# A change to a kernel

A Trainium2 kernel in raw Bass. Each change is traced through the code before it is run; then its result is given, and at the end why.

## The inputs

The reference program's inputs, by name, type and shape:

~~~text
x: float32 [32, 128, 128]
ctx_512: float32 [32, 128, 64]
L0_attn_w_qkv: float32 [384, 128]
L0_attn_w_out: float32 [128, 128]
L0_attn_b_out: float32 [128]
L0_attn_proj: float32 [8, 16, 128]
L0_xattn_Wq: float32 [128, 128]
L0_xattn_bq: float32 [128]
L0_xattn_Wk: float32 [64, 128]
L0_xattn_bk: float32 [128]
L0_xattn_Wv: float32 [64, 128]
L0_xattn_bv: float32 [128]
L0_xattn_Wo: float32 [128, 128]
L0_xattn_bo: float32 [128]
L0_ffn_Wr: float32 [128, 32]
L0_ffn_br: float32 [32]
L0_ffn_Wg_s: float32 [128, 64]
L0_ffn_bg_s: float32 [64]
L0_ffn_Wu_s: float32 [128, 64]
L0_ffn_bu_s: float32 [64]
L0_ffn_Wd_s: float32 [64, 128]
L0_ffn_bd_s: float32 [128]
L0_ffn_Wg: float32 [32, 128, 64]
L0_ffn_bg: float32 [32, 64]
L0_ffn_Wu: float32 [32, 128, 64]
L0_ffn_bu: float32 [32, 64]
L0_ffn_Wd: float32 [32, 64, 128]
L0_ffn_bd: float32 [32, 128]
~~~

## The kernel

This version passes the check below. Parts that the changes do not touch are left out, as marked.

~~~python
from contextlib import ExitStack
import concourse.bass as bass
from concourse import mybir
F32 = mybir.dt.float32
F32R = mybir.dt.float32r
ALU = mybir.AluOpType
ACT = mybir.ActivationFunctionType
AX = mybir.AxisListType
P = 128
D = 128
EPS = 1e-5
TPG = 4
# ... lines 13 to 27 left out
def ds(i, n):
    return bass.ds(i, n)
def decoder_layer(nc, x_in, ctx_in, w_qkv, w_out, b_out, proj, Wq, bq, Wk, bk, Wv, bv, Wo, bo,
                  Wr, br, Wg_s, bg_s, Wu_s, bu_s, Wd_s, bd_s, Wg, bg, Wu, bu, Wd, bd, out, phases=3):
    NT = x_in.shape[0] * x_in.shape[1] // P
    G = NT // TPG
# ... lines 34 to 37 left out
    with ExitStack() as ctx:
        def sb(name, shape, dt=F32):
            return ctx.enter_context(nc.sbuf_tensor(name, shape, dt))
        def sem(name):
            return ctx.enter_context(nc.semaphore(name))
        bank = [ctx.enter_context(nc.psum_tensor(f"bank{i}", [P, 512], F32)) for i in range(8)]
        tbank = bank[7]
        X = sb("X", [P, NT, D])
# ... lines 46 to 49 left out
        mv = sb("mv", [P, TPG, 2])
        veps = sb("veps", [P, TPG])
        rstd = sb("rstd", [P, TPG])
        xn = sb("xn", [P, TPG, D])
# ... lines 54 to 64 left out
        CL = sb("CL", [P, 2 * AH, NF], F32R)
# ... lines 66 to 128 left out
        lg = sb("lg", [P, TPG, E])
        sig = sb("sig", [P, TPG, E])
        zap = sb("zap", [P, TPG, E])
        wsel = sb("wsel", [P, TPG, E])
        wfull = sb("wfull", [P, TPG, E])
        top8 = sb("top8", [P, TPG, 8])
        wsum = sb("wsum", [P, TPG])
        winv = sb("winv", [P, TPG])
        WS = KS[0][:, :].rearrange("p (t c) -> p t c", c=P)
        WT = CS
        silu = [part(i) for i in range(2)]
        upm = [part(2 + i) for i in range(2)]
        hid = [part(4 + i) for i in range(3)]
        HH = [HM[0][:, :], HM[1][:, :], WQS[0][:, :, :, :, :].rearrange("p g j t d -> p (g j t d)")]
        HL = [KS[1][:, :], HC[:, :], WQS[1][:, :, :, :, :].rearrange("p g j t d -> p (g j t d)")]
        YS = part(7)
        OST = [part(8 + i).rearrange("p (b d) -> p b d", d=D) for i in range(2)]
        ld_w = sem("ld_w")
        ld_x0 = sem("ld_x0")
        ld_x = sem("ld_x")
        c_pool = sem("c_pool")
        c_wT = sem("c_wT")
        c_hi = sem("c_hi")
        c_lo = sem("c_lo")
# ... lines 153 to 158 stand in the diff
        xt_lo_ok = sem("xt_lo_ok")
        a_feat = sem("a_feat")
        a_exp = sem("a_exp")
        a_mink = sem("a_mink")
        a_neg = sem("a_neg")
        a_phi = sem("a_phi")
        a_score = sem("a_score")
        a_mask = sem("a_mask")
        a_o = sem("a_o")
        a_os = sem("a_os")
        a_vp = sem("a_vp")
        a_v1 = sem("a_v1")
        a_ot = sem("a_ot")
        a_den = sem("a_den")
        a_rden = sem("a_rden")
        a_norm = sem("a_norm")
        a_ontp = sem("a_ontp")
        a_ont = sem("a_ont")
        a_proj = sem("a_proj")
        a_xb = sem("a_xb")
        a_x1 = sem("a_x1")
        ld_c = [sem(f"ld_c{i}") for i in range(2)]
        ld_b = sem("ld_b")
        s_pool = sem("s_pool")
# ... lines 183 to 188 left out
        b_split = sem("b_split")
# ... lines 190 to 212 left out
        s_zero = sem("s_zero")
# ... lines 214 to 255 left out
        def some(g):
            return not isinstance(g, int) or 0 <= g < G
        def later(g):
            return not isinstance(g, int) or 0 < g <= G
        def steps(step):
            def body(g, par):
                for gi in range(XG):
                    step(g, gi, par)
            return body
        def needed(count):
            return not isinstance(count, int) or count > 0
# ... lines 267 to 274 left out
        def is_first(g):
            return isinstance(g, int) and g == 0
        def is_last(g):
            return isinstance(g, int) and g == G - 1
        @block.sync
        def _(sp):
            sp.dma_start(X[:, 0:TPG, :], x_tiles[:, 0:TPG, :]).then_inc(ld_x0, 16)
# ... lines 282 to 286 left out
            sp.dma_start(X[:, TPG:NT, :], x_tiles[:, TPG:NT, :]).then_inc(ld_x, 16)
# ... lines 288 to 324 left out
            def load_ctx(g, par):
                for i in range(2):
                    sp.dma_start(ctxr[par][:, :, i, :], ctx_tiles[:, ds(g * TPG, TPG), :]).then_inc(ld_c[par], 16)
            load_ctx(0, 0)
            def xattn(g, par):
                for gi in range(XG):
# ... lines 331 to 335 left out
                    if some(g1):
                        if not (isinstance(q1, int) and q1 < 0):
# ... lines 338 to 344 left out
            def store(g, par):
                sp.wait_ge(f_o, g + 1)
                sp.dma_start(out_tiles[:, ds(g * TPG, TPG), :], OST[par]).then_inc(st_y[par], 16)
            if phases > 2:
                walk(sp, store)
                for i in range(2):
                    sp.wait_ge(st_y[i], G * 8)
            if phases == 2:
                sp.wait_ge(b_x2, G)
                sp.dma_start(out_tiles, X[:, :, :]).then_inc(st_out, 16)
                sp.wait_ge(st_out, 16)
            if phases == 1:
                sp.wait_ge(a_x1, G)
                sp.dma_start(out_tiles, X[:, :, :]).then_inc(st_out, 16)
                sp.wait_ge(st_out, 16)
        @block.gpsimd
        def _(pool):
            pool.memset(ident[:, :], 0.0).then_inc(c_pool, 1)
            pool.wait_ge(c_pool, 1)
            pool.affine_select(out=ident[:, :], in_=ident[:, :], compare_op=ALU.not_equal, fill=1.0,
                               base=0, pattern=[[-1, P]], channel_multiplier=1).then_inc(c_pool, 1)
            pool.memset(neg_half[:, :], -0.5).then_inc(c_pool, 1)
            pool.memset(eps_b[:, :], EPS).then_inc(c_pool, 1)
            pool.memset(blockmask[:, :], 0.0).then_inc(c_pool, 1)
            for j in range(P // BLK):
                pool.wait_ge(c_pool, 5 + j)
                pool.memset(blockmask[j * BLK:(j + 1) * BLK, j * BLK:(j + 1) * BLK], 1.0).then_inc(c_pool, 1)
            pool.wait_ge(c_pool, 9)
# ... lines 373 to 388 stand in the diff
                        split_experts(0, GATE)
            def residual_bias(g):
                if not is_first(g):
                    pool.wait_ge(a_x1, g)
                pool.tensor_tensor(xb[:, :, :], X[:, ds(g * TPG, TPG), :],
                                   bout_b[:, :].unsqueeze(1).to_broadcast([P, TPG, D]),
                                   ALU.add).then_inc(a_xb, 1)
            pool.wait_ge(ld_w, 5 * 16)
            pool.wait_ge(ld_x, 16)
            pool.memset(bqs[:, :], 0.0).then_inc(s_pool, 1)
            pool.memset(bks[:, :], 0.0).then_inc(s_pool, 1)
            pool.memset(lo_c[:, :], 0.0).then_inc(s_pool, 1)
            pool.wait_ge(s_pool, 3)
            pool.memset(lo_c[CW:P, :], 1.0).then_inc(s_pool, 1)
            pool.wait_ge(s_pool, 4)
            for i in range(2):
                pool.memset(V2[i][:, :, :, :], 0.0).then_inc(s_pool, 1)
                pool.wait_ge(s_pool, 5 + 3 * i)
                for half in range(2):
                    pool.memset(V2[i][:, half::2, :, 16 * half + XHD:16 * half + XHD + 1], 1.0).then_inc(s_pool, 1)
            for i in range(2):
                pool.memset(WQS[i][:, :, :, 3, :].bitcast(F32), 0.0).then_inc(s_pool, 1)
                pool.memset(WKS[i][:, :, :, 3, :].bitcast(F32), 0.0).then_inc(s_pool, 1)
            pool.wait_ge(s_pool, SPOOL)
# ... lines 413 to 416 left out
            pool.wait_ge(f_zero, 3)
            pool.wait_ge(c_wT, 5)
            pool.memset(raw[:, :, NP, FI:P], 0.0).then_inc(f_zero, 1)
            pool.wait_ge(f_zero, 4)
            def split_experts(i, dst):
                pool.wait_ge(ld_raw, 4 * 16)
                pool.wait_ge(f_zero, 4)
                pool.tensor_copy(dst[0][:, :, :], raw[:, i]).then_inc(f_pool, 1)
                pool.wait_ge(f_pool, 2 * i + 1)
                pool.tensor_tensor(dst[1][:, :, :], raw[:, i], dst[0][:, :, :].bitcast(F32),
                                   ALU.subtract).then_inc(f_pool, 1)
            for i in range(2):
                pool.memset(KB[i].bitcast(F32), 0.0).then_inc(s_zero, 1)
            walk(pool, attn)
            residual_bias(G - 1)
            def residual_bias_x(g):
                if is_first(g):
                    pool.wait_ge(a_x1, G)
                else:
                    pool.wait_ge(b_x2, g)
                pool.tensor_tensor(xb[:, :, :], X[:, ds(g * TPG, TPG), :],
                                   bo_b[:, :].unsqueeze(1).to_broadcast([P, TPG, D]),
                                   ALU.add).then_inc(b_xb, 1)
            def xattn(g, par):
# ... lines 441 to 447 stand in the diff
                    pool.wait_ge(b_kb[0], 8 * G)
                    pool.wait_ge(b_kb[1], 8 * G)
                    pool.memset(WS[:, :, 2 * E:P].bitcast(F32), 0.0).then_inc(f_zero, 1)
            if phases > 1:
                pool.wait_ge(ld_b, LDB)
                pool.wait_ge(a_score, G * AH)
                for i in range(2, 4):
                    pool.memset(KB[i].bitcast(F32), 0.0).then_inc(s_zero, 1)
                xattn(-1, 1)
                walk(pool, xattn)
                xattn(G, 0)
            def hid_lo(g, u):
                pool.wait_ge(f_hh, g * NU + u + 1)
                if needed(slot_user(g, u)):
                    pool.wait_ge(f_d, slot_user(g, u))
                pool.tensor_tensor(HL[u % 3], hid[u % 3], HH[u % 3].bitcast(F32), ALU.subtract).then_inc(f_hl, 1)
            def experts(g, par):
# ... lines 465 to 471 stand in the diff
                    src = hi[:, :, :] if hi is CH else hi[:, :]
                    dst = lo[:, :, :] if hi is CH else lo[:, :]
                    pool.tensor_tensor(dst, raw_w, src.bitcast(F32), ALU.subtract).then_inc(f_wd[1], 1)
                walk(pool, experts)
        @block.scalar
        def _(act):
            def xt_hi(n, par):
                act.wait_ge(xt_full, n + 1)
                act.activation(XTH[par][:, :], tbank[:, :], ACT.Copy).then_inc(xt_hi_ok, 1)
            act.wait_ge(c_wT, 1)
            act.activation(WVH[:, :], bank[6][:, 0:D], ACT.Copy).then_inc(c_hi, 1)
            act.activation(WOT[:, :], bank[6][:, D:2 * D], ACT.Copy).then_inc(c_hi, 1)
            for i, q in enumerate(FOLDS):
                if i == 2:
                    xt_hi(0, 0)
                act.wait_ge(c_wT, i + 2)
                act.activation(CH[:, 4 * q:4 * q + 4, :], bank[i][:, :].rearrange("p (h f) -> p h f", f=NF),
                               ACT.Copy).then_inc(c_hi, 1)
            def drain_outputs(g):
                act.wait_ge(a_o, g * AH + AH)
                for r in range(2):
                    act.activation(OS[r][:, :, :], bank[5 + r][:, :].rearrange("p (b s) -> p b s", s=P),
                                   ACT.Copy).then_inc(a_os, 1)
            def ont_copy(g):
# ... lines 496 to 545 left out
                act.wait_ge(b_st, q * 4 + b + 1)
                act.activation(PT[gi][:, b, :, :], bank[5 + b % 2][:, :].rearrange("p (j q) -> p j q", q=P),
                               ACT.Exp, scale=float(XHD) ** -0.5).then_inc(b_exp, 1)
            def step(g, gi, par):
                if True:
                    g1, _, _, q1 = after(g, gi, par, 1)
                    g3, gi3, _, q3 = after(g, gi, par, 3)
                    q0 = g * XG + gi
                    if gi == 0 and some(g - 1):
                        drain_outputs_x(g - 1, 0)
                    if gi == 2 and some(g - 1):
                        drain_outputs_x(g - 1, 1)
                    if some(g3):
                        hi_part(0, q3, gi3)
                    if some(g):
                        exp_scores(q0, gi, 0)
                    if some(g1) and not (isinstance(q1, int) and q1 < 0):
                        act.wait_ge(b_mtp, q1 + 1)
                        if needed(q1 - 1):
                            act.wait_ge(b_mq, (q1 - 1) * 32)
                        act.activation(MT[(gi + 1) % 2][:, :], bank[1][0:32, 0:P], ACT.Copy).then_inc(b_mt, 1)
                    if gi == 0 and some(g + 1):
                        ctx_hi(g + 1)
                    if gi == 3 and some(g - 1):
                        ont_copy_x(g - 1)
                    if some(g):
                        exp_scores(q0, gi, 1)
                    if some(g3):
                        if isinstance(g, int) and g < 0:
                            act.wait_ge(s_zero, gi3 + 1)
                        if needed(q3 * 4 - 12):
                            act.wait_ge(b_st, q3 * 4 - 12)
                        act.wait_ge(b_split, q3 * 2 + 1)
                        to, frm = head_copy(gi3, 0)
                        act.activation(to, frm, ACT.Copy).then_inc(b_kb[0], 1)
                        hi_part(1, q3, gi3)
                    if some(g):
                        exp_scores(q0, gi, 2)
                    if some(g3):
                        to, frm = head_copy(gi3, 1)
                        act.activation(to, frm, ACT.Copy).then_inc(b_kb[0], 1)
                    if some(g):
                        exp_scores(q0, gi, 3)
                    if gi == 0 and later(g + 1):
                        xt_hi(g + 1 + G, 1 - par)
            if phases > 1:
                act.wait_ge(s_dve, SDVE)
                act.wait_ge(s_pool, SPOOL)
                act.wait_ge(f_pool, 2)
                ctx_hi(0)
                drain_outputs(G - 1)
                step(-1, 1, 1)
                step(-1, 2, 1)
                ont_copy(G - 1)
                step(-1, 3, 1)
                walk(act, steps(step))
            def sigmoids(g):
                act.wait_ge(r_lg, g + 1)
                act.activation(sig[:, :, :], lg[:, :, :], ACT.Sigmoid).then_inc(r_sig, 1)
            def weights_copy(g, par):
# ... lines 606 to 618 left out
            def experts(g, par):
                for u in range(NU):
# ... lines 621 to 631 left out
                    if not is_last(g):
                        if u == 6:
                            xt_hi(g + 1 + 2 * G, 1 - par)
                        if u == 9:
                            sigmoids(g + 1)
                        if u == 16:
                            weights_copy(g + 1, 1 - par)
            if phases > 2:
                step(G, 0, 0)
                act.wait_ge(f_prep, FPREP)
                sigmoids(0)
                act.wait_ge(ld_f, LDF)
                act.wait_ge(f_zero, 3)
                act.wait_ge(b_st, G * 16)
                act.activation(CH[:, :, :], WD[:, 0:NP, :], ACT.Copy).then_inc(f_wd[0], 1)
                act.activation(WDS[0][:, :], WD[:, NP, :], ACT.Copy).then_inc(f_wd[0], 1)
                step(G, 1, 0)
                step(G, 2, 0)
                weights_copy(0, 0)
                walk(act, experts)
                hid_hi(G - 1, NP)
                drain_sum(G - 1)
        @block.vector
        def _(dve):
            def ln_moments(n, g):
                for t in range(TPG):
                    dve.bn_stats(stats[:, t, :], X[:, ds(g * TPG + t, 1), :])
# ... lines 659 to 676 stand in the diff
                if i == 2:
                    xt_lo(0, 0)
                dve.wait_ge(c_hi, i + 3)
                dve.tensor_tensor(CL[:, 4 * q:4 * q + 4, :],
                                  bank[i][:, :].rearrange("p (h f) -> p h f", f=NF),
                                  CH[:, 4 * q:4 * q + 4, :].bitcast(F32), ALU.subtract).then_inc(c_lo, 1)
            def mask_scores(gh, par):
                dve.wait_ge(a_score, gh)
                dve.tensor_tensor(AM[par][:, :, :], bank[4][:, :].rearrange("p (b s) -> p b s", s=P),
                                  blockmask[:, :].unsqueeze(1).to_broadcast([P, TPG, P]),
                                  ALU.mult).then_inc(a_mask, 1)
            def normalise(g, r):
                ot = tbank[:, :].rearrange("p (b j c) -> p b j c", b=TPG, c=32)
                dve.wait_ge(a_ot, g * 2 + r + 1)
                dve.tensor_scalar(den[:, :, 0:4], ot[:, :, :, AHD], DEN_EPS, None, ALU.add).then_inc(a_den, 1)
                dve.wait_ge(a_den, g * 2 + r + 1)
                dve.reciprocal(rden[:, :, 0:4], den[:, :, 0:4]).then_inc(a_rden, 1)
                dve.wait_ge(a_rden, g * 2 + r + 1)
                dve.tensor_tensor(ON[:, :, r * 64:r * 64 + 64].rearrange("p b (j c) -> p b j c", c=AHD),
                                  ot[:, :, :, 0:AHD],
                                  rden[:, :, 0:4].unsqueeze(3).to_broadcast([P, TPG, 4, AHD]),
                                  ALU.mult).then_inc(a_norm, 1)
            def residual(g):
                dve.wait_ge(a_proj, g + 1)
                dve.wait_ge(a_xb, g + 1)
                dve.tensor_tensor(X[:, ds(g * TPG, TPG), :], tbank[:, :].rearrange("p (b d) -> p b d", d=D),
                                  xb[:, :, :], ALU.add).then_inc(a_x1, 1)
            def attn(g, par):
                for h in range(AH):
                    gh = g * AH + h
                    dve.wait_ge(a_exp, gh * 2 + 1)
                    ek = expf[(2 * h) % 4]
                    eq = expf[(2 * h + 1) % 4]
                    dve.tensor_scalar(ek[:, :], ek[:, :], 1.0, None, ALU.min).then_inc(a_mink, 1)
                    dve.wait_ge(a_mink, gh + 1)
                    dve.scalar_tensor_tensor(out=phiK[h % 2][:, :], in0=bank[(2 * h) % 4][:, :], scalar=1.0,
                                             in1=ek[:, :], op0=ALU.add, op1=ALU.max).then_inc(a_phi, 1)
                    if not (is_first(g) and h == 0):
                        mask_scores(gh, (h + 1) % 2)
                    dve.wait_ge(a_exp, gh * 2 + 2)
                    dve.scalar_tensor_tensor(out=phiQ[h % 2][:, :], in0=bank[(2 * h + 1) % 4][:, :], scalar=0.0,
                                             in1=eq[:, :], op0=ALU.max, op1=ALU.add).then_inc(a_phi, 1)
                    if h == 5 and is_first(g):
                        stack_weights()
                    if h == 2 and not is_first(g):
                        normalise(g - 1, 0)
                    if h == 3 and not is_first(g):
# ... lines 724 to 731 stand in the diff
                        small_weights()
                    if h == 7 and not is_first(g):
                        residual(g - 1)
            def small_weights():
                dve.wait_ge(ld_f, LDF)
                dve.tensor_copy(WR[0][:, :], wr_sb[:, :]).then_inc(f_prep, 1)
                dve.tensor_copy(BD[0][:, :], bd_rows[:, :]).then_inc(f_prep, 1)
                dve.wait_ge(f_prep, 2)
                dve.tensor_tensor(WR[1][:, :], wr_sb[:, :], WR[0][:, :].bitcast(F32), ALU.subtract).then_inc(f_prep, 1)
                dve.tensor_tensor(BD[1][:, :], bd_rows[:, :], BD[0][:, :].bitcast(F32), ALU.subtract).then_inc(f_prep, 1)
                dve.wait_ge(f_bt, 1)
                dve.tensor_copy(BT[:, :], tbank[:, 0:64]).then_inc(f_prep, 1)
            def stack_weights():
                cnt = [0]
                def done(ins):
                    cnt[0] += 1
                    ins.then_inc(s_dve, 1)
                dve.wait_ge(ld_b, LDB)
                dve.wait_ge(s_pool, SPOOL)
                for i, w in enumerate((wqx, wkx)):
                    done(dve.tensor_copy(wx_hi[:, i, :], w[:, :]))
                done(dve.tensor_copy(WVX[0][:, :], wvx[:, :]))
                dve.wait_ge(s_dve, 3)
                for i, w in enumerate((wqx, wkx)):
                    done(dve.tensor_tensor(wx_lo[:, i, :], w[:, :], wx_hi[:, i, :].bitcast(F32), ALU.subtract))
                done(dve.tensor_tensor(WVX[1][:, :], wvx[:, :], WVX[0][:, :].bitcast(F32), ALU.subtract))
# ... lines 758 to 770 left out
                done(dve.tensor_scalar(bqm[:, :], bqs[:, :], lo_q[:, 0:1], None, ALU.mult))
                done(dve.tensor_scalar(bkm[:, :], bks[:, :], lo_k[:, 0:1], None, ALU.mult))
# ... lines 773 to 777 left out
            def ctx_lo(g, par):
                dve.wait_ge(b_cm, g + 1)
                dve.tensor_tensor(CS[par][:, :], tbank[:, :], HC[:, :].bitcast(F32), ALU.subtract).then_inc(b_cs, 1)
            def normalise_x(g, r):
# ... lines 782 to 785 left out
                dve.tensor_tensor(ON[:, :, r * 64:r * 64 + 64].rearrange("p b (c d) -> p b c d", d=XHD),
                                  ot[:, :, :, 0:XHD],
                                  rden[:, :, :].unsqueeze(3).to_broadcast([P, TPG, 8, XHD]),
                                  ALU.mult).then_inc(b_norm, 1)
            def residual_x(g):
                dve.wait_ge(b_proj, g + 1)
                dve.wait_ge(b_xb, g + 1)
                dve.tensor_tensor(X[:, ds(g * TPG, TPG), :], tbank[:, :].rearrange("p (b d) -> p b d", d=D),
                                  xb[:, :, :], ALU.add).then_inc(b_x2, 1)
            def split(f, q, gi):
# ... lines 796 to 802 left out
                dve.scalar_tensor_tensor(out=dst, in0=bank[f][:, :], scalar=bias[:, gi:gi + 1],
                                         in1=HM[f][:, :].bitcast(F32), op0=ALU.add,
                                         op1=ALU.subtract).then_inc(b_split, 1)
            def maxima(q, gi, b):
                dve.wait_ge(b_s, q * 4 + b + 1)
                dve.tensor_reduce(negm[gi % 2][:, :, b], bank[2 + b % 2][:, :].rearrange("p (j k) -> p j k", k=P),
                                  AX.X, ALU.max, negate=True).then_inc(b_max, 1)
            def split_maxima(q, gi):
                dve.wait_ge(b_max, q * 4 + 4)
                if needed(q):
                    dve.wait_ge(b_mtp, q)
                dve.tensor_copy(MM[:, 0, :, :], negm[gi % 2][:, :, :]).then_inc(b_mm, 1)
                dve.wait_ge(b_mm, q * 2 + 1)
                dve.tensor_tensor(MM[:, 1, :, :], negm[gi % 2][:, :, :], MM[:, 0, :, :].bitcast(F32),
                                  ALU.subtract).then_inc(b_mm, 1)
            def values_bias(g, par):
                dve.wait_ge(b_vp, g + 1)
                if needed(g - 1):
                    dve.wait_ge(b_pv, (g - 1) * 8)
                for half in range(2):
                    dve.tensor_tensor(
                        V2[par][:, half::2, :, 16 * half:16 * half + XHD],
                        tbank[:, :].rearrange("p (c j d) -> p c j d", j=4, d=XHD)[:, half::2],
                        bv_b[:, :, :].rearrange("p b (g j d) -> p (b g) j d", g=XG, d=XHD)[:, half::2],
                        ALU.add).then_inc(b_v2, 1)
            def step(g, gi, par):
                if True:
                    g2, gi2, _, q2 = after(g, gi, par, 2)
                    g3, gi3, _, q3 = after(g, gi, par, 3)
                    s2 = some(g2) and not (isinstance(q2, int) and q2 < 0)
                    if s2:
                        maxima(q2, gi2, 0)
                    if some(g3):
                        split(0, q3, gi3)
                    if s2:
                        maxima(q2, gi2, 1)
                    if some(g3):
                        dve.wait_ge(b_split, q3 * 2 + 1)
                        if isinstance(g, int) and g < 0:
                            dve.wait_ge(s_zero, gi3 + 1)
                        if needed(q3 * 4 - 12):
                            dve.wait_ge(b_st, q3 * 4 - 12)
                        for j in range(2, 4):
                            to, frm = head_copy(gi3, j)
                            dve.tensor_copy(to, frm).then_inc(b_kb[1], 1)
                    if gi == 0 and some(g + 1):
                        ctx_lo(g + 1, 1 - par)
                    if gi == 1 and some(g - 1):
                        normalise_x(g - 1, 0)
                    if gi == 2 and some(g + 1):
                        values_bias(g + 1, 1 - par)
                    if some(g3):
                        split(1, q3, gi3)
                    if s2:
                        maxima(q2, gi2, 2)
                        maxima(q2, gi2, 3)
                        split_maxima(q2, gi2)
                    if gi == 0 and later(g + 1):
                        xt_lo(g + 1 + G, 1 - par)
                    if gi == 1 and later(g + 2):
                        ln_moments(g + 2 + G, 0 if isinstance(g, int) and g == G - 2 else g + 2)
                    if gi == 2 and some(g - 1):
# ... lines 865 to 876 stand in the diff
                step(-1, 3, 1)
                walk(dve, steps(step))
            def selector():
                dve.wait_ge(b_st, G * 16)
                dve.tensor_tensor(SEL.rearrange("p u (e c) -> p (u e) c", e=2),
                                  ident[:, 0:E].unsqueeze(2).to_broadcast([P, E, FI]),
                                  ident[:, E:2 * E].unsqueeze(2).to_broadcast([P, E, FI]),
                                  ALU.add).then_inc(f_sel, 1)
            def route_logits(g):
                dve.wait_ge(r_lp, g + 1)
                if not is_first(g):
                    dve.wait_ge(r_sig, g)
                dve.tensor_tensor(lg[:, :, :], tbank[:, 0:TPG * E].rearrange("p (t e) -> p t e", e=E),
                                  br_b[:, :].unsqueeze(1).to_broadcast([P, TPG, E]), ALU.add).then_inc(r_lg, 1)
                dve.drain()
                for t in range(TPG):
                    dve.max(top8[:, t, :], lg[:, t, :])
            def route_top(g):
                dve.drain()
                for t in range(TPG):
                    dve.match_replace(zap[:, t, :], top8[:, t, :], lg[:, t, :], -3.0e38).then_inc(r_zap, 1)
            def route_weights(g, half):
                steps = [g * 8 + 4 * half]
                def done(ins):
                    steps[0] = steps[0] + 1
                    ins.then_inc(r_w, 1)
                    dve.wait_ge(r_w, steps[0])
                if half == 0:
# ... lines 905 to 907 left out
                    done(dve.tensor_tensor(wsel[:, :, :], wfull[:, :, :], sig[:, :, :], ALU.mult))
                    done(dve.tensor_reduce(wsum[:, :], wsel[:, :, :], AX.X, ALU.add))
                    done(dve.tensor_scalar(winv[:, :], wsum[:, :], 1e-9, None, ALU.add))
                else:
                    done(dve.reciprocal(wsum[:, :], winv[:, :]))
                    done(dve.tensor_tensor(wfull[:, :, :], wsel[:, :, :],
                                           wsum[:, :].unsqueeze(2).to_broadcast([P, TPG, E]), ALU.mult))
                    done(dve.tensor_copy(WS[:, :, 0:E], wfull[:, :, :]))
                    done(dve.tensor_tensor(WS[:, :, E:2 * E], wfull[:, :, :], WS[:, :, 0:E].bitcast(F32),
                                           ALU.subtract))
            def output(g, par):
                dve.wait_ge(f_yt, g + 1)
                if not (isinstance(g, int) and g < 2):
                    dve.wait_ge(st_y[par], (g - par) * 8)
                dve.tensor_tensor(OST[par], X[:, ds(g * TPG, TPG), :],
                                  tbank[:, :].rearrange("p (b d) -> p b d", d=D), ALU.add).then_inc(f_o, 1)
            def experts(g, par):
                for u in range(NU):
                    n = g * NU + u
                    k = (par + u) % 2
                    dve.wait_ge(f_s, n + 1)
                    dve.wait_ge(f_u, n + 1)
                    if needed(slot_user(g, u)):
                        dve.wait_ge(f_hl, slot_user(g, u))
                    dst = upm[k] if u < NP else hid[u % 3]
                    dve.scalar_tensor_tensor(out=dst, in0=bank[2 + k][:, :], scalar=BT[:, 32 + u:33 + u],
                                             in1=silu[k], op0=ALU.add, op1=ALU.mult).then_inc(f_t, 1)
                    if u < NP:
                        dve.wait_ge(f_w, g * NP + u + 1)
                        dve.wait_ge(f_t, n + 1)
                        dve.tensor_tensor(hid[u % 3], upm[k], bank[4 + u % 2][:, :], ALU.mult).then_inc(f_h, 1)
                    if u == 4 and not is_first(g):
                        output(g - 1, 1 - par)
                    if u == 3 and is_first(g):
                        residual_x(G - 1)
# ... lines 943 to 950 stand in the diff
                            route_logits(g + 1)
                        if u == 10:
                            route_top(g + 1)
                        if u == 12 or u == 13:
                            route_weights(g + 1, u - 12)
            if phases > 2:
                step(G, 0, 0)
                route_logits(0)
                route_top(0)
                step(G, 1, 0)
                route_weights(0, 0)
                route_weights(0, 1)
                step(G, 2, 0)
                selector()
                walk(dve, experts)
                output(G - 1, 1)
        @block.tensor
        def _(pe):
            def product3(dst, wh, wl, mh, ml, start=True, stop=True):
                pe.matmul(dst, wh, mh, start=start, stop=False)
                pe.matmul(dst, wh, ml, start=False, stop=False)
                return pe.matmul(dst, wl, mh, start=False, stop=stop)
            def transposes(src, n=TPG):
                for t in range(n):
# ... lines 975 to 981 stand in the diff
            pe.transpose(bank[6][:, 0:D], wv_rows[:, :], ident[:, :])
            pe.transpose(bank[6][:, D:2 * D], wout_rows[:, :], ident[:, :]).then_inc(c_wT, 1)
            for i, q in enumerate(FOLDS):
                if i == 2:
                    norm_transposed(0)
                for j in range(4):
                    h = 4 * q + j
                    last = pe.matmul(bank[i][:, j * NF:(j + 1) * NF], wqk_rows[:, h, :], proj_sb[:, h % AH, :],
                                     start=True, stop=True)
                last.then_inc(c_wT, 1)
            def scores(gh, par):
                pe.wait_ge(a_phi, gh * 2 + 2)
                if not (isinstance(gh, int) and gh == 0):
                    pe.wait_ge(a_mask, gh)
                for b in range(TPG):
                    last = pe.matmul(bank[4][:, b * P:(b + 1) * P], phiK[par][:, b * P:(b + 1) * P],
                                     phiQ[par][:, b * P:(b + 1) * P], start=True, stop=True)
                last.then_inc(a_score, 1)
            def outputs(gh, h):
                pe.wait_ge(a_mask, gh + 1)
                j = h % 4
                for b in range(TPG):
                    last = pe.matmul(bank[5 + h // 4][32 * j:32 * j + 32, b * P:(b + 1) * P],
                                     V1[:, b, h, :], AM[h % 2][:, b, :], start=True, stop=True)
                last.then_inc(a_o, 1)
# ... lines 1007 to 1021 left out
            def attn(g, par):
                for h in range(AH):
# ... lines 1024 to 1043 left out
                    if h == 1:
                        if isinstance(g, int) and g == 1:
# ... lines 1046 to 1107 left out
            def maxima_transposed(q):
                pe.wait_ge(b_mm, q * 2 + 2)
                pe.wait_ge(b_split, min(q * 2 + 4, 8 * G) if isinstance(q, int) else q * 2 + 4)
# ... lines 1111 to 1149 left out
            def step(g, gi, par):
                if True:
# ... lines 1152 to 1154 left out
                    g3, gi3, par3, q3 = after(g, gi, par, 3)
                    s1 = some(g1) and not (isinstance(q1, int) and q1 < 0)
                    s2 = some(g2) and not (isinstance(q2, int) and q2 < 0)
                    ga, para = (g, par) if gi >= 2 else (g - 1, 1 - par)
                    if some(g3):
                        project_k(g3, q3, gi3, par3)
# ... lines 1161 to 1166 left out
                    if gi == 0 and later(g + 1):
                        if needed(g - 1):
                            pe.wait_ge(b_x2, g - 1)
                        elif isinstance(g, int) and g == 1:
# ... lines 1171 to 1181 left out
                    if gi == 2 and some(g + 1):
                        if some(g - 1):
                            pe.wait_ge(b_norm, (g - 1) * 2 + 1)
                        elif isinstance(g, int) and g < 0:
# ... lines 1186 to 1195 left out
                    if some(g3):
                        project_q(g3, q3, gi3, par3)
# ... lines 1198 to 1200 left out
                        scores_by_query(q2, gi2, 2)
                    if some(g):
                        scores_by_key(q0, gi, 2)
                    if gi == 0 and later(g + 1):
                        if some(g + 1):
                            pe.wait_ge(b_cs, g + 2)
                        norm_transposed(g + 1 + G)
                    if gi == 2 and some(g - 1):
                        pe.wait_ge(b_norm, (g - 1) * 2 + 1)
                        if some(g + 1):
                            pe.wait_ge(b_v2, g * 2 + 4)
                        token_major_x(g - 1, 1)
                    if gi == 3 and some(g - 1):
                        project_x(g - 1)
                    if s2:
                        scores_by_query(q2, gi2, 3)
                    if some(g):
                        scores_by_key(q0, gi, 3)
                    if some(ga):
                        attend(ga, para, 1 - gi // 2, 2 * (gi % 2) + 1)
            if phases > 1:
                scores(G * AH - 1, 1)
                outputs(G * AH - 2, AH - 2)
                pe.wait_ge(a_x1, G - 1)
# ... lines 1225 to 1234 stand in the diff
                pe.wait_ge(b_v2, 2)
                feature_major(G - 1)
                project(G - 1)
                step(-1, 3, 1)
                walk(pe, steps(step))
            def logits(g, par):
                for t in range(TPG):
                    c = slice(t * P, (t + 1) * P)
                    last = product3(tbank[:, t * E:(t + 1) * E], XTH[par][:, c], XTL[par][:, c],
                                    WR[0][:, :], WR[1][:, :])
                last.then_inc(r_lp, 1)
            def weights_transposed(g):
                pe.wait_ge(r_w, g * 8 + 8)
                transposes(WS.bitcast(F32)).then_inc(r_wp, 1)
            def down(g, par, u):
                if u == 0:
                    if not is_first(g):
                        pe.wait_ge(f_y, g)
                    pe.matmul(bank[6][:, :], BD[0][:, :], WT[par][:, :], start=True, stop=False)
                    pe.matmul(bank[6][:, :], BD[1][:, :], WT[par][:, :], start=False, stop=False)
                n = g * NU + u
                pe.wait_ge(f_hl, n + 1)
                product3(bank[6][:, :], WDH[u], WDL[u], HH[u % 3], HL[u % 3],
                         start=False, stop=(u == NP)).then_inc(f_d, 1)
            def sum_transposed(g):
                pe.wait_ge(f_y, g + 1)
                transposes(YS.rearrange("p (t c) -> p t c", c=P)).then_inc(f_yt, 1)
            def experts(g, par):
                for u in range(NU):
# ... lines 1264 to 1289 left out
                    if not is_last(g):
# ... lines 1291 to 1301 left out
            if phases > 2:
                step(G, 0, 0)
# ... lines 1304 to 1306 left out
                step(G, 1, 0)
                step(G, 2, 0)
# ... lines 1309 to 1341 left out
~~~

## The check

Each version is built for the chip and then run in the instruction-level simulator with its race detector on. The run must end, and the outputs must be finite and agree with the reference within bounds. A version can fail by a data race, a semaphore race, a deadlock, NaN or inf, wrong values, a read of memory that it has not written, or a refusal by the build. The simulator fills memory that was never written with NaN and refuses most reads of bytes that still belong to an earlier tile.

## Change 1, to the kernel above

~~~diff
--- before.py
+++ after.py
@@ -153,6 +153,7 @@
         ln_mv = sem("ln_mv")
         ln_eps = sem("ln_eps")
         ln_rstd = sem("ln_rstd")
+        ln_xc = sem("ln_xc")
         ln_xn = sem("ln_xn")
         xt_full = sem("xt_full")
         xt_hi_ok = sem("xt_hi_ok")
@@ -373,16 +374,23 @@
             pool.memset(V1[:, :, :, :], 0.0).then_inc(c_pool, 1)
             pool.wait_ge(c_pool, 10)
             pool.memset(V1[:, :, :, AHD:AHD + 1], 1.0).then_inc(c_pool, 1)
-            def rstd_of(n):
+            def layer_norm(n, g):
                 pool.wait_ge(ln_mv, n * TPG + TPG)
+                pool.tensor_tensor(xn[:, :, :], X[:, ds(g * TPG, TPG), :],
+                                   mv[:, :, 0].unsqueeze(2).to_broadcast([P, TPG, D]),
+                                   ALU.subtract).then_inc(ln_xc, 1)
                 pool.tensor_tensor(veps[:, :], mv[:, :, 1], eps_b[:, :], ALU.add).then_inc(ln_eps, 1)
                 pool.wait_ge(ln_eps, n + 1)
                 pool.tensor_tensor(rstd[:, :], veps[:, :], neg_half[:, :], ALU.pow).then_inc(ln_rstd, 1)
-            rstd_of(0)
+                pool.wait_ge(ln_xc, n + 1)
+                pool.wait_ge(ln_rstd, n + 1)
+                pool.tensor_tensor(xn[:, :, :], xn[:, :, :], rstd[:, :].unsqueeze(2).to_broadcast([P, TPG, D]),
+                                   ALU.mult).then_inc(ln_xn, 1)
+            layer_norm(0, 0)
             def attn(g, par):
                 for h in range(AH):
                     if h == 1:
-                        rstd_of(g + 1)
+                        layer_norm(g + 1, 0 if is_last(g) else g + 1)
                     if h == 2 and not is_first(g):
                         residual_bias(g - 1)
                     if h == 7 and is_first(g):
@@ -441,7 +449,7 @@
                 if some(g - 1):
                     residual_bias_x(g - 1)
                 if later(g + 2):
-                    rstd_of(g + 2 + G)
+                    layer_norm(g + 2 + G, 0 if isinstance(g, int) and g == G - 2 else g + 2)
                 if is_last(g):
                     pool.wait_ge(b_st, 16 * g + 8)
                     split_experts(1, UP)
@@ -465,7 +473,7 @@
                 for u in range(NU):
                     hid_lo(g, u)
                     if u == 1 and not is_last(g):
-                        rstd_of(g + 1 + 2 * G)
+                        layer_norm(g + 1 + 2 * G, g + 1)
             if phases > 2:
                 for hi, lo, raw_w in ((CH, CL, WD[:, 0:NP, :]), (WDS[0], WDS[1], WD[:, NP, :])):
                     pool.wait_ge(f_wd[0], 2)
@@ -659,18 +667,12 @@
                 dve.drain()
                 for t in range(TPG):
                     dve.bn_aggr(mv[:, t, :], stats[:, t, :]).then_inc(ln_mv, 1)
-            def ln_apply(n, g):
-                dve.wait_ge(ln_rstd, n + 1)
-                for t in range(TPG):
-                    dve.tensor_scalar(xn[:, t:t + 1, :], X[:, ds(g * TPG + t, 1), :], mv[:, t, 0:1],
-                                      rstd[:, t:t + 1], ALU.subtract, ALU.mult).then_inc(ln_xn, 1)
             def xt_lo(n, par):
                 dve.wait_ge(xt_hi_ok, n + 1)
                 dve.tensor_tensor(XTL[par][:, :], tbank[:, :], XTH[par][:, :].bitcast(F32),
                                   ALU.subtract).then_inc(xt_lo_ok, 1)
             dve.wait_ge(ld_x0, 16)
             ln_moments(0, 0)
-            ln_apply(0, 0)
             dve.wait_ge(c_hi, 2)
             dve.tensor_tensor(WVL[:, :], bank[6][:, 0:D], WVH[:, :].bitcast(F32), ALU.subtract).then_inc(c_lo, 1)
             for i, q in enumerate(FOLDS):
@@ -724,8 +726,6 @@
                         normalise(g - 1, 1)
                     if h == 1:
                         ln_moments(g + 1, 0 if is_last(g) else g + 1)
-                    if h == 4:
-                        ln_apply(g + 1, 0 if is_last(g) else g + 1)
                     if h == 6:
                         xt_lo(g + 1, 1 - par)
                     if h == 7 and is_first(g):
@@ -865,12 +865,10 @@
                         normalise_x(g - 1, 1)
                     if gi == 3 and some(g - 1):
                         residual_x(g - 1)
-                    if gi == 3 and later(g + 2):
-                        ln_apply(g + 2 + G, 0 if isinstance(g, int) and g == G - 2 else g + 2)
             if phases > 1:
                 ctx_lo(0, 0)
+                normalise(G - 1, 0)
                 step(-1, 1, 1)
-                normalise(G - 1, 0)
                 normalise(G - 1, 1)
                 step(-1, 2, 1)
                 residual(G - 1)
@@ -943,8 +941,6 @@
                     if not is_last(g):
                         if u == 1:
                             ln_moments(g + 1 + 2 * G, g + 1)
-                        if u == 3:
-                            ln_apply(g + 1 + 2 * G, g + 1)
                         if u == 6:
                             xt_lo(g + 1 + 2 * G, 1 - par)
                         if u == 9:
@@ -975,7 +971,7 @@
                     last = pe.transpose(tbank[:, t * P:(t + 1) * P], src[:, t, :], ident[:, :])
                 return last
             def norm_transposed(n):
-                pe.wait_ge(ln_xn, n * TPG + TPG)
+                pe.wait_ge(ln_xn, n + 1)
                 transposes(xn).then_inc(xt_full, 1)
             pe.wait_ge(c_pool, 2)
             pe.wait_ge(ld_w, 5 * 16)
@@ -1225,10 +1221,10 @@
                 ctx_transposed(0, 0)
                 outputs(G * AH - 1, AH - 1)
                 pe.wait_ge(s_dve, SDVE)
-                step(-1, 1, 1)
                 pe.wait_ge(a_os, G * 2)
                 pe.wait_ge(b_cs, 1)
                 token_major(G - 1, 0)
+                step(-1, 1, 1)
                 pe.wait_ge(a_norm, (G - 1) * 2 + 1)
                 token_major(G - 1, 1)
                 step(-1, 2, 1)
~~~

### Trace

1. Hunks in order.
   - A new semaphore `ln_xc`.
   - Pool: `rstd_of(n)` becomes `layer_norm(n, g)`. It subtracts the mean from X into `xn` (`ln_xc`), forms `veps` and `rstd` as before, then multiplies `xn` in place (`ln_xn`, +1 per n). The calls sit in the prologue, `attn` h==1, `xattn` and `experts` u==1.
   - Vector: `ln_apply` and its calls go (prologue, h==4, gi==3, u==3). `normalise(G - 1, 0)` moves ahead of `step(-1, 1, 1)`.
   - PE: `norm_transposed` waits for `n + 1`, not `n * TPG + TPG`. The `a_os` and `b_cs` waits and `token_major(G - 1, 0)` move ahead of `step(-1, 1, 1)`.

2. Counts. Old `ln_xn` rose by 4 per n; now one increment follows the multiply, so n=0 gives 1, n=1 gives 2, n=2G gives 2G+1. `pe.wait_ge(ln_xn, n + 1)` matches. `ln_xc`, `ln_eps` and `ln_rstd` also rise once per n, each waited for at `n + 1`. Each layer-norm semaphore has one incrementing engine, and PE's wait sees only the finished multiply. Counts agree.

3. Operands. `mv[:, :, 0].unsqueeze(2).to_broadcast([P, TPG, D])` reads element step 2 along `[P, TPG, 2]`, then step 0. `rstd[:, :]` is broadcast the same way. All are fp32 in SBUF and start at partition 0; Pool touches no PSUM here. `residual_bias` already runs a Pool `tensor_tensor` with a broadcast operand and a `ds(g * TPG, TPG)` slice of X. The arithmetic, (x − mean)·rstd, is unchanged.

4. Inside Pool: can the multiply start before the subtract or the power has landed? The Trainium skill's GPSIMD page warns that consecutive Pool instructions do not hold the eight cores together. Here `pool.wait_ge(ln_xc, n + 1)` and `pool.wait_ge(ln_rstd, n + 1)` precede the multiply, and `ln_eps` precedes the power. The in-place operands have identical shapes.

5. Is the old `xn` still being transposed when Pool's subtract overwrites it? Pool itself waits only for `ln_mv` at `n * TPG + TPG`. On the Vector queue, `xt_lo(n-1)` comes before `ln_moments(n)`, and it carries `dve.wait_ge(xt_hi_ok, n)`, which ACT raises after `xt_full` reaches n.
   - n=1: `xt_lo(0, 0)` is in the FOLDS loop, `ln_moments(1, 1)` at h==1 of group 0.
   - n=G: `xt_lo(G-1)` is at h==6 of group G-2, `ln_moments(G, 0)` at h==1 of group G-1.
   - n=G+1: `xt_lo(G)` is at h==6 of group G-1, the moments in `step(-1, 1, 1)`.
   - n=2G: in group G-2, gi==0 does `xt_lo(2G-1)` and gi==1 does `ln_moments(2G, 0)`.
   - n=2G+1: `xt_lo(2G)` runs at gi==0 of group G-1, the moments at u==1 of experts group 0.
   On every trip `ln_mv` for n implies that the transposes of n-1 are finished, so the overwrite is ordered.

6. Can `bn_aggr` for n+1 overwrite `mv` while Pool still reads it? The Vector engine no longer waits for `ln_rstd`, which used to guard this. The same chain replaces it: `ln_moments(n+1)` follows `xt_lo(n)`, which needs `xt_full`, which needs `ln_xn` at n+1, which needs Pool's subtract and power complete. `veps` and `rstd` are Pool's own, reused only after that chain.

7. X read by Pool. For n=0, `ln_mv` follows `dve.wait_ge(ld_x0, 16)`. For n from 1 to G-1, Pool has passed `pool.wait_ge(ld_x, 16)` before `walk(pool, attn)`. For n=G and later the Vector engine wrote X in `residual` or `residual_x`. `ln_moments` contains `dve.drain()` between `bn_stats` and `bn_aggr`, so earlier Vector writes have finished before `ln_mv` rises. For n=2G-1, `residual(G - 1)` stands before `step(-1, 3, 1)`, ahead of the moments in group G-3. The reverse hazard: `residual(g)` waits for `a_xb` and `a_proj`, downstream of that group's transposes, so it cannot overwrite X under the subtract. `residual_x` has the analogous `b_proj` chain.

8. Other protection lost with the removed `ln_rstd` waits. The prologue wait had ordered the Vector engine after Pool's constants. `mask_scores` reads `blockmask`; it waits for `a_score`, whose inputs descend from `norm_transposed(0)`, which waits for `ln_xn` at 1, issued after `pool.wait_ge(c_pool, 9)`. `residual` waits for `a_xb`, `stack_weights` for `s_pool`, and head copies for `s_zero`. Nothing printed leaned on the removed wait alone.

9. Does Pool now form a cycle? Its only outside wait in `layer_norm` is `ln_mv`, exactly where `rstd_of` had it. In `xattn(-1, 1)` it needs `ln_moments(G+1)` from the Vector `step(-1, 1, 1)`, which needs `s_zero` at 1, given before `walk(pool, attn)`. In `experts`, the Vector u==1 moments do not need Pool's u==2 `hid_lo`. No cycle appears there.

10. The moved block. PE order is now `ctx_transposed(0, 0)`, `outputs`, `s_dve`, `a_os` at 2G, `b_cs` at 1, `token_major(G-1, 0)`, `step(-1, 1, 1)`, then `a_norm`. ACT raises `a_os` in `drain_outputs(G - 1)`, ahead of its own `step(-1, 1, 1)`, fed by the `outputs` already issued. The Vector engine raises `b_cs` in `ctx_lo(0, 0)`, still first. It then waits for `a_ot` at (G-1)·2+1, from `token_major`, which no longer follows the step. Both engines moved together, so there is no deadlock.

11. `tbank` in that block: could the context transposes still be read when `token_major` writes? `pe.wait_ge(b_cs, 1)` follows both ACT's and the Vector engine's reads, since `ctx_lo` waits for `b_cm`. Among the printed lines of `step`, `tbank` work occurs at gi==0 and gi==2, or under `some(g - 1)`, which is false for g=-1; lines 1171 to 1181 are left out. `token_major(G-1, 1)` still waits for `a_norm`. `ON` is free: `residual(G-2)` at h==7 waited for `a_proj`, after the previous `ON` was transposed and projected.

12. Weighing. The riskiest new access is Pool's subtract into `xn` with no wait of its own on `xt_full`. It is closed by `dve.wait_ge(xt_hi_ok, n + 1)` in `xt_lo`, ahead of the next `ln_mv` increments on the same queue. The second risk, the handoff reorder, moves matching ends on PE and Vector. No printed line leaves a fault, so the forecast is that the version should pass.

Verdict before the run: it passes the check (chance of passing: 88 in 100).

### Result

The version failed with a data race.

~~~text
RaceCondition: Single-core race (core 0)
WRITE(CL) without proper synchronization with prior op WRITE(CL) which is Pool instruction #84, but this WRITE is only synchronized with Pool instructions through #83.
Prior Instruction I-482 :  PL Memset out=[dt.float32@CL_set:[[2048, 128], [1, 2048]]] mode=Const constant=0  update:S[s_zero]++1
Current Instruction I-4050 : DVE TensorCopy wait:S[b_split]>=7 out=[dt.float32r@CL_set+131328:[[2048, 32], [512, 4], [1, 128]]] in=[dt.float32@KS1_set+32768:[[512, 32], [1, 512]]]  update:S[b_kb1]++1
~~~

## Trying a fix

The message sets Pool's memset #84 of `CL` (update `s_zero`) against a Vector head copy waiting for `b_split>=7`: `q3 * 2 + 1` makes q3 = 3, in `step(0, 0, ...)`. The zero wait requires `g < 0`, so it reached only 3 in `step(-1, 3, 1)`, hence "through #83"; #84 is the fourth zeroing. Removing `ln_apply(G + 1, ...)` from `step(-1, 3, 1)` lost an `ln_rstd` wait behind all four, contradicting trace step 8. ACT's copies inherited that order through `b_split`. Both engines need count 4 where q3 = 3, so their conditions are widened. Similarly, `ln_xn` for n=2G+1 once ordered PE after `residual_x(G - 1)`, a `tbank` reader; the moments at u==1 precede it. Left-out PE lines may cover that; `b_x2` at G restores it.

~~~diff
--- before.py
+++ after.py
@@ -580,5 +580,5 @@
                         exp_scores(q0, gi, 1)
                     if some(g3):
-                        if isinstance(g, int) and g < 0:
+                        if isinstance(g, int) and g < 1:
                             act.wait_ge(s_zero, gi3 + 1)
                         if needed(q3 * 4 - 12):
@@ -839,5 +839,5 @@
                     if some(g3):
                         dve.wait_ge(b_split, q3 * 2 + 1)
-                        if isinstance(g, int) and g < 0:
+                        if isinstance(g, int) and g < 1:
                             dve.wait_ge(s_zero, gi3 + 1)
                         if needed(q3 * 4 - 12):
@@ -973,4 +973,6 @@
             def norm_transposed(n):
                 pe.wait_ge(ln_xn, n + 1)
+                if isinstance(n, int) and n == 2 * G + 1:
+                    pe.wait_ge(b_x2, G)
                 transposes(xn).then_inc(xt_full, 1)
             pe.wait_ge(c_pool, 2)
~~~

In `step(0, 0, ...)` gi3 is 3, so ACT and Vector now wait for `s_zero` at 4 before writing the fourth buffer; later waits there are already met. Pool issues the fourth memset straight after the third, so no cycle follows. The PE wait restores an order the old `ln_xn` gave, and `b_x2` reaches G without that transpose. The remaining risk is another lost order in left-out lines, which keeps passing likely but not certain. Chance of passing: 83 in 100.

The patched version passed the check.

The run confirms that with these waits the race is gone; the patched version was not run on a chip. The Vector wait cures the reported pair, and the ACT wait the same gap at ACT's copies, which no message reports, though `g < 1` also repeats waits already met at gi 1 to 3. The PE hunk is a guess at left-out lines: no run shows that `b_x2` at G was missing, nor tested a hunk alone. It may be more order than needed, holding those transposes for `residual_x(G - 1)`. The moved layer norm stays.

## Why change 1 failed

The rule that decides the case: a wait for a count covers only what the signalling engine did, or had itself waited for, up to that count, and order that came through another semaphore goes when that wait goes. It comes from the message and the code. The same guard stands in the passing kernel, where the head copies of the first g = 0 step were protected by the `ln_rstd` wait at G + 2, raised in `xattn(-1, 1)`.

The Trainium skill's overview also calls unsynchronised access to the same memory a real hazard. On a chip a late memset could zero copied heads (not run).

The trace in hindsight. Step 8 went wrong. It said "head copies for `s_zero`" and "Nothing printed leaned on the removed wait alone" without running the guard `if isinstance(g, int) and g < 0:` for the first step with g = 0, although the copies run three positions ahead. Four memsets are printed, `range(2)` and then `range(2, 4)`.

Step 8 also weighed only the removed prologue wait, not the one at gi==3. Step 6 replaced the lost `ln_rstd` order only for `mv`. The substitute chain, `xt_lo(g + 1 + G, 1 - par)`, comes after the head copies in `step(0, 0, ...)`, so it arrives too late for them.

Step 12's conclusion that no printed line leaves a fault falls with step 8. The counts in steps 2 and 5 and the reordering in step 10 recount correctly.

To carry over. When a change moves work off an engine and removes its semaphore waits, list at each removed site every earlier instruction that the wait covered, on the signalling engine and on the engines it had waited for. Do the same for a wait that stays but whose signal moves to another engine. Then run the guards of later waits for each trip, including the first trip where a prologue condition turns false.
